# A change to a kernel

A Trainium2 kernel in raw Bass. Each change is traced through the code before it is run; then its result is given, and at the end why.

## The inputs

From the reference program:

~~~python
kernel_name = 'mk_xattn_ffn_d1_seqx_r4_6466b8'
~~~

The reference program's inputs, by name, type and shape:

~~~text
x: float32 [16, 128, 512]
ctx_2048: float32 [16, 128, 512]
L0_xattn_Wq: float32 [512, 512]
L0_xattn_Wk: float32 [128, 512]
L0_xattn_Wv: float32 [128, 512]
L0_xattn_Wfc: float32 [512, 512]
L0_xattn_bfc: float32 [512]
L0_ffn_w_gating: float32 [2, 512, 2048]
L0_ffn_w_linear: float32 [2048, 512]
~~~

## The kernel

This version passes the check below. Parts that the changes do not touch are left out, as marked.

~~~python
from contextlib import ExitStack
import concourse.bass as bass
from concourse import mybir
F32 = mybir.dt.float32
F32R = mybir.dt.float32r
F16 = mybir.dt.float16
BF16 = mybir.dt.bfloat16
FP8 = mybir.dt.float8e4
ALU = mybir.AluOpType
ACT = mybir.ActivationFunctionType
AX_X = mybir.AxisListType.X
AX_XY = mybir.AxisListType.XY
P = 128
D = 512
KT = D // P
BATCHES = 16
SEQ = 128
NB = 2
TOK = NB * SEQ
NP = BATCHES // NB
RING = 4 * NB
HEADS, GROUPS, HD = 32, 8, 16
HPG = HEADS // GROUPS
PAIRS = GROUPS // 2
# ... lines 25 to 29 left out
TILES = NB * GROUPS
# ... lines 31 to 37 left out
SUMS = NB * USES
CHUNK = 1024
MAX_ROWS = 2
SROWS = 96
SBANKS = 2 * HPG
UH = 4
UPB = HT // UH
W_KV, W_Q, W_FC, W_GATE, W_LIN = 0, 1, 3, 5, 5 + HT
CHUNKS = W_LIN + HT // 2
STAGES = 6
W_PLACE = ["q0", "q1", "q2", "st0", "st1"]
W_PLACE += ["x4", "st2", "st3", "st4", "x6", "st5", "g0", "g1"]
W_PLACE += ["st0", "st1", "st2", "st3", "st4", "st5", "st0", "st1"]
W_PLACE += ["st2", "st3", "st4", "st5", "st0", "st1", "st2", "st3"]
W_DVE = [8, 25, 26, 27, 28]
# ... lines 53 to 81 stand in the diff
IN_PROJECT = ((2, 4), (KT, 5))
BEHIND_UNIT = {2: (6, 7), 3: (8,), 4: (9, 10), 5: (11, 12), 6: (13, 14), 7: (15,)}
def up_batches(p):
    if p < 1:
        return []
    if p == 1:
        return [0, 1, 2]
    got = [NB * p - 1, NB * p]
    return got + [NB * p + 1] if p == NP - 1 else got
def units(p):
    if p == 1:
        order = ((0, 0), (1, 0), (0, 1), (1, 1), (2, 0), (2, 1), (0, 2), (1, 2), (2, 2), (0, 3), (1, 3), (2, 3))
        return list(order)
    return [(b, v) for b in up_batches(p) for v in range(UPB)]
# ... lines 96 to 101 stand in the diff
        cuts = ((0, 3, 6, 9, 12, 14, 16), (0, 3, 6, 9, 12, 16), (0, 3, 6, 9, 12, 16))
        begins = (0, 7, 13)
    elif p == NP - 1:
        cuts = ((0, 2, 2, 2, 2, 2, 5, 8, 11, 13, 16), (0, 3, 6, 7, 10, 10, 10, 12, 14, 16))
        begins = (0, 10)
    else:
        cuts = (tuple(range(0, HT + 1, 2)),) * 2
        begins = (0, GROUPS + 1)
    return [(b, at, cut) for b, at, cut in zip(got, begins, cuts)]
def units_through(p):
    return sum(len(units(r)) for r in range(p + 1))
def chain_in_e(b):
    return b == 0 or (b % NB == 1 and b < BATCHES - 1)
def early_bank(q, i, s):
    if q >= 2 and i and s in SPARE_S:
        return SPARE_BANK
    return EARLY_BANK[s] if q >= 2 and i == 0 and s < len(EARLY_BANK) else None
def bank_sequence():
    seq = [(("X", 0, 0), "G0"), (("X", 0, 1), "G1"), (("K", 0), "A0"), (("V", 0), "A1"),
           (("Q", 0, 0), "T0"), (("Q", 0, 1), "T1")]
# ... lines 122 to 129 stand in the diff
    for p in range(1, NP):
        q = p + 1
        if q < NP:
            keys += [("M", p, 1)] if p == 1 else [("K", q), ("V", q), ("M", p, 1)]
            keys += [("X", q, 0), ("X", q, 1), ("Q", q, 0), ("Q", q, 1)]
            keys += [("S", q, i, s) for i in range(NB) for s in range(SBANKS) if not early_bank(q, i, s)]
        else:
            keys += [("M", p, 1)]
    seq += [(key, f"A{n % 2}") for n, key in enumerate(keys)]
    at, last, in_front = {}, {}, {}
    for key, name in seq:
        at[key] = name
        in_front[key] = last.get(name)
        last[name] = key
    return at, in_front
BANK_AT, BANK_USER = bank_sequence()
def xattn_ffn_kernel(nc, x_d, ctx_d, w_d, bfc_d, out_d):
    ctx = ExitStack()
    with ctx:
# ... lines 149 to 154 left out
        wq = sb("wq", [P, 2, KT, D], F32R)
        wfc = sb("wfc", [P, 2, KT, D], F32R)
        wgate8 = sb("wgate8", [P, HT, KT, 2, P], FP8)
        wlin8 = sb("wlin8", [P, HT, D], FP8)
        bias = sb("bias", [P, D], F32)
# ... lines 160 to 166 left out
        xr = sb("xr", [P, RING, D], F32)
        cin = sb("cin", [P, KT, TOK], F32)
        cx = sb("cx", [P, 2, KT, TOK], F32R)
        cq = sb("cq", [P, 2, KT, TOK], F32R)
        xn = sb("xn", [P, NB, D], F32)
        khl = sb("khl", [P, 2, 2, TOK], F32R)
        kmask = sb("kmask", [P, PAIRS, 2, TOK], F32R)
        with nc.sbuf_tensor("raw", [P, PAIRS, CHUNK], F32) as raw:
            pass
        qs = sb("qs", [P, PAIRS, HPG, TOK], F32R)
        ks = sb("ks", [P, 2, PAIRS, 2, TOK], F32R)
# ... lines 178 to 187 left out
        ao = sb("ao", [P, NB, D], F32)
        aoT = sb("aoT", [P, 2, KT, P], F32R)
        xn2 = sb("xn2", [P, NB, D], FP8)
# ... lines 191 to 200 left out
        rstd1 = sb("rstd1", [P, NB], F32)
# ... lines 202 to 205 left out
        bank = [ctx.enter_context(nc.psum_tensor(f"bank{i}", [P, D], F32)) for i in range(8)]
        A, T, O, G = bank[0:2], bank[2:4], bank[4:6], bank[6:8]
        bank_named = {f"{name}{n}": pair[n] for name, pair in (("A", A), ("T", T), ("O", O), ("G", G)) for n in range(2)}
        up_bank = [(G[0], G[1]), (O[0], O[1])]
        x_in = [sem(f"x_in{r}") for r in range(RING)]
        c_in = sem("c_in")
        w_in = {name: sem(f"w_in_{name}") for name in dict.fromkeys(W_PLACE)}
# ... lines 213 to 224 left out
        stat1, mv1_ok, var1_ok, rstd1_ok, xn_ok = (
            sem("stat1"), sem("mv1_ok"), sem("var1_ok"), sem("rstd1_ok"), sem("xn_ok"))
        xT_done, xT_hi, xT_lo = sem("xT_done"), sem("xT_hi"), sem("xT_lo")
# ... lines 228 to 232 left out
        root1_ok, root2_ok = sem("root1_ok"), sem("root2_ok")
        s_done, max_ok, mT_done, mrow_ok = sem("s_done"), sem("max_ok"), sem("mT_done"), sem("mrow_ok")
        st_done, p32_ok, phi_ok, plo_ok = sem("st_done"), sem("p32_ok"), sem("phi_ok"), sem("plo_ok")
        pv_done, orec_ok, osum_ok, ao_ok = sem("pv_done"), sem("orec_ok"), sem("osum_ok"), sem("ao_ok")
        aoT_done, aoT_hi, aoT_lo, fc_done = sem("aoT_done"), sem("aoT_hi"), sem("aoT_lo"), sem("fc_done")
# ... lines 238 to 260 left out
        def chunk_free(c):
            if c < W_GATE:
                return w_lo[c], W_PARTS[c]
            return (w_cast, W_CLAMPED.index(c) + 1) if c in W_CLAMPED else (w_conv, W_DVE.index(c) + 1)
        def last_of(name):
            return max(c for c in range(CHUNKS) if W_PLACE[c] == name)
        def bank_free(key):
# ... lines 268 to 272 left out
            if kind == "X":
                return xT_lo, NB * q + key[2] + 1
            if kind == "Q":
                return q_lo, 2 * q + key[2] + 1
            if kind == "S":
                return max_ok, TILES * q + SBANKS * key[2] + key[3] + 1
            return mrow_ok, NB * q + key[2] + 1
        def bank_of(*key):
            if key[0] == "S" and early_bank(*key[1:]):
                return bank_named[early_bank(*key[1:])]
            return bank_named[BANK_AT[key]]
        def m_bank(q, i):
            return T[1] if q >= 2 and i == 0 else bank_of("M", q, i)
        def early_done(q, name):
            return TILES * q + EARLY_BANK.index(name) + 1
# ... lines 288 to 291 left out
        def chain_banks(b):
            if chain_in_e(b):
                return G[1], G[1], G[1]
            if b == BATCHES - 2:
                return G[1], G[1], T[0]
            return (G[1] if b % NB == 0 else T[0]), T[1], T[0]
        def lin_bank(b):
            if b >= BATCHES - 4:
                return A[b % 2]
            return G[0]
        block = ctx.enter_context(nc.Block())
        @block.sync
        def _(sp):
# ... lines 305 to 321 left out
            def mask_k(q):
                sp.wait_ge(k_hi, 2 * (q + 1))
                sp.wait_ge(s_done, TILES * q)
# ... lines 325 to 327 left out
            def stack_k(q, hp):
                if hp == 0:
                    sp.wait_ge(k_lo, 2 * (q + 1))
                    if q >= 2:
                        sp.wait_ge(st_done, TILES * (q - 1))
                for slot, part in enumerate((0, 0, 1)):
                    sp.dma_start(ks[32 * slot:32 * slot + 32, q % 2, hp, :, :].bitcast(F32),
                                 khl[32 * hp:32 * hp + 32, part, :, :].bitcast(F32)).then_inc(k_stacked, 16)
            def stack_q(q, hp):
# ... lines 337 to 341 left out
                if q:
                    sp.wait_ge(st_done, TILES * (q - 1) + GROUPS + 2 * (hp + 1))
                if q == 0:
                    sp.wait_ge(wk_lo, 1)
                for slot, part in enumerate((0, 1, 0)):
# ... lines 347 to 428 left out
            for r in range(RING):
                sp.wait_ge(stored[r], 16 * (BATCHES // RING))
        @block.tensor
        def _(pe):
# ... lines 433 to 439 left out
            def warm_up():
                pe.wait_ge(consts, 1)
                for _ in range(WARM):
                    pe.transpose(O[1][:, 0:P], ident[:, :], ident[:, :])
            def project_k(q, lo, hi):
                if lo == 0:
                    if q == 0:
                        pe.wait_ge(wk_lo, 1)
                    pe.wait_ge(c_lo, 2 * (q + 1))
                    take_bank("K", q)
                for k in range(lo, hi):
                    mm = three(bank_of("K", q)[:, 0:TOK], [wk[:, p, k, :] for p in range(2)],
                               [cx[:, p, k, :] for p in range(2)], k == 0, k == KT - 1)
                if hi == KT:
                    mm.then_inc(k_done, 1)
            def project_v(q, b):
                if b == 0:
                    if q == 0:
                        pe.wait_ge(*chunk_free(W_KV))
                    take_bank("V", q)
                out = bank_of("V", q)[:, 2 * P * b:2 * P * b + 2 * P]
                for k in range(KT):
                    for part in (1, 0):
                        mm = pe.matmul(out, cx[:, part, k, tok(b)], wv[:, k, :, :].rearrange("p a n -> p (a n)"),
                                       start=k == 0 and part == 1, stop=k == KT - 1 and part == 0)
                if b == NB - 1:
                    mm.then_inc(v_done, 1)
            def turn_x(q, i):
                if q == 0 and i == 0:
                    pe.wait_ge(consts, 1)
                pe.wait_ge(xn_ok, NB * q + i + 1)
                take_bank("X", q, i)
                for k in range(KT):
                    mm = pe.transpose(bank_of("X", q, i)[:, k * P:(k + 1) * P], xn[:, i, k * P:(k + 1) * P], ident[:, :])
                mm.then_inc(xT_done, 1)
            def project_q(q, j, lo, hi):
                h = j // 2
                if j == 0 and lo == 0:
                    pe.wait_ge(xT_lo, NB * q + NB)
                if j % 2 == 0 and lo == 0:
                    take_bank("Q", q, h)
                out = bank_of("Q", q, h)[:, (j % 2) * TOK:(j % 2) * TOK + TOK]
# ... lines 482 to 488 left out
            def scores(q, i, s):
# ... lines 490 to 492 left out
                if i == 0 and s % SBANKS in (0, SBANKS // 2):
                    pe.wait_ge(q_hi, 2 * q + j // 2 + 1)
                name = early_bank(q, i, s)
                if name and i:
                    before = SPARE_S.index(s)
                    if before:
                        pe.wait_ge(max_ok, TILES * q + SBANKS + SPARE_S[before - 1] + 1)
                    else:
                        pe.wait_ge(x2T_ok, NB * (q - 1) + 1)
                elif name:
                    pe.wait_ge(phi_ok, TILES * q - 1 + int(name[1]))
                else:
                    take_bank("S", q, i, s)
                pe.matmul(bank_of("S", q, i, s)[:, :], cq[:, 0, j, tok(i)], kmask[:, 2 * half:2 * half + 2, :, tok(i)],
                          start=True, stop=True).then_inc(s_done, 1)
            def turn_max(q, i):
                pe.wait_ge(max_ok, TILES * q + SBANKS * (i + 1))
                if i or q < 2:
                    take_bank("M", q, i)
# ... lines 512 to 514 left out
            def scores_t(p, n):
# ... lines 516 to 524 left out
                if n >= 2:
                    pe.wait_ge(phi_ok, TILES * p + n - 1)
                elif p >= 2:
                    if n == 0:
                        pe.wait_ge(max_ok, TILES * p + SBANKS + SPARE_S[-1] + 1)
                    else:
                        pe.wait_ge(x1_ok, NB * (p - 1) + 1)
                elif p == 1:
                    pe.wait_ge(phi_ok, TILES * p - 1 + n)
# ... lines 534 to 536 left out
            def weigh_values(p, n):
# ... lines 538 to 541 left out
                if n % 2 == 0:
                    if m >= 2 or p == 1:
                        pe.wait_ge(ao_ok, SUMS * p + m - 1)
                    elif p == 0:
                        if m:
                            pe.wait_ge(max_ok, TILES)
                    else:
                        pe.wait_ge(gelu_ok, units_through(p - 1))
                        pe.wait_ge(ff_ok, units_through(p - 1))
                pe.wait_ge(plo_ok, TILES * p + n + 1)
                for j in range(HPG):
                    c = (HPG * (n % 2) + j) * VW
                    out = O[m % 2][:, c:c + VW]
                    pe.matmul(out, plo[:, (TILES * p + n) % PBUF, j * SEQ:(j + 1) * SEQ], vt[:, p % 2, i, g, :],
                              start=True, stop=False)
                    mm = pe.matmul(out, phi[:, (TILES * p + n) % PBUF, j * SEQ:(j + 1) * SEQ], vt[:, p % 2, i, g, :],
                                   start=False, stop=True)
                mm.then_inc(pv_done, 1)
            def turn_out(b):
                p = b // NB
                if b == BATCHES - 1:
                    pe.wait_ge(x2T_ok, b)
                elif not chain_in_e(b) or b == 1:
# ... lines 565 to 570 stand in the diff
                mm.then_inc(aoT_done, 1)
            def project_out(b, lo, hi):
                if lo == 0:
                    if b == 0:
                        pe.wait_ge(*chunk_free(W_FC))
                        pe.wait_ge(*chunk_free(W_FC + 1))
                    if b == BATCHES - 1:
                        pe.wait_ge(x1_ok, b)
                    elif not chain_in_e(b) and b < BATCHES - 2:
                        pe.wait_ge(phi_ok, TILES * (b // NB + 1))
# ... lines 581 to 587 stand in the diff
                               [wfc[:, h, k, :] for h in range(2)], k == 0, k == KT - 1)
                if hi == KT:
                    mm.then_inc(fc_done, 1)
            def turn_x2(b):
                if b == 0:
                    pe.wait_ge(ident8_ok, 1)
                if chain_in_e(b):
                    pe.wait_ge(x1_ok, b + 1)
                else:
                    pe.wait_ge(phi_ok, TILES * (b // NB + 1) - 1)
                    if b // NB + 1 < NP:
                        pe.wait_ge(max_ok, early_done(b // NB + 1, "T0"))
                pe.wait_ge(xn2_ok, b + 1)
                for k in range(KT):
                    mm = pe.matmul(chain_banks(b)[2][:, k * P:(k + 1) * P], xn2[:, b % NB, k * P:(k + 1) * P], ident8[:, :],
                                   start=True, stop=True)
                mm.then_inc(x2T_done, 1)
            def up(p, k, part):
                b, v = units(p)[k]
# ... lines 607 to 618 left out
                else:
# ... lines 620 to 623 left out
                    if part and p < NP - 1:
                        pe.wait_ge(aoT_lo, NB * p + 1)
# ... lines 626 to 632 left out
            def down(b, lo, hi):
                if lo == 0:
                    pe.wait_ge(act_ok, unit_last(b) + 1)
                    if b >= BATCHES - 2:
                        pe.wait_ge(out_ok, b - 1)
                    elif b >= BATCHES - 4:
                        pe.wait_ge(mrow_ok, BATCHES)
# ... lines 640 to 680 left out
            for s in range(4, SBANKS):
                scores(0, 0, s)
            project_k(1, 0, KT)
            turn_max(0, 0)
            for b in range(NB):
                project_v(1, b)
            for p in range(NP):
                q, plan = p + 1, PLANS[p]
                chain, c_b = plan["chain"], max(0, NB * p - 1)
                early = second = 0
                for n in range(SLOTS):
                    if n < TILES:
                        scores_t(p, n)
                    for s in range(second, second + plan["second"].get(n, 0)):
                        scores(p, 1, s)
                    second += plan["second"].get(n, 0)
                    if p < 2 and n == plan["max"]:
# ... lines 698 to 704 stand in the diff
                    if n == plan["even"]:
                        turn_out(NB * p)
                    if n >= LAG and n - LAG < TILES:
                        weigh_values(p, n - LAG)
                    for b, at, cut in downs(p):
                        if at <= n < at + len(cut) - 1:
                            down(b, cut[n - at], cut[n - at + 1])
                    if q < NP:
                        prepare(q, n)
                    if p >= 2 and n == plan["max"]:
                        turn_max(p, 1)
                    for k in range(KT):
                        if n == chain["project"][k]:
                            project_out(c_b, k, k + 1)
                        if q == NP and n == EVEN_LAST["project"][k]:
                            project_out(NB * p, k, k + 1)
                    if n == chain["turn2"]:
                        turn_x2(c_b)
                    if q < NP:
                        for s in range(early, early + plan["early"].get(n, 0)):
                            scores(q, 0, s)
                        early += plan["early"].get(n, 0)
                c_b = NB * p
                for k in range(len(units(p))):
                    if p == NP - 1 and k == 4:
                        turn_out(c_b + 1)
                    if q < NP and k == M_UNIT:
                        turn_max(q, 0)
                    up(p, k, 0)
                    if k == 1 and q < NP:
                        at = 0
                        for cut, s in IN_PROJECT:
                            project_out(c_b, at, cut)
                            scores(q, *divmod(s, SBANKS))
                            at = cut
                    if k == 3:
# ... lines 741 to 747 stand in the diff
                            project_out(c_b + 1, 0, KT)
                        if k == 7:
                            down(c_b - 1, 0, HT // 2)
                            turn_x2(c_b + 1)
                            down(c_b - 1, HT // 2, HT)
            down(BATCHES - 2, 0, HT)
            down(BATCHES - 1, 0, HT)
        @block.scalar
        def _(act):
            def weight_hi(c, pairs):
                act.wait_ge(*chunk_in(c))
                for dst, src in pairs:
                    ins = act.copy(dst, src)
                ins.then_inc(w_hi, 1)
            def square_hi(c, w, h):
                weight_hi(c, [(w[:, 0, 2 * h:2 * h + 2, :], chunk_place(c).rearrange("p (k n) -> p k n", k=2))])
            def chunk_cast(c):
                act.wait_ge(w_clamp, W_CLAMPED.index(c) + 1)
                act.activation(chunk_fp8(c), chunk_place(c), ACT.Copy, saturate=False).then_inc(w_cast, 1)
            def context_hi(q, h):
                if h == 0:
                    act.wait_ge(c_in, 16 * (q + 1))
                    if q == 1:
                        act.wait_ge(v_done, 1)
                    elif q:
                        act.wait_ge(q_done, 2 * q)
                act.copy(cx[:, 0, 2 * h:2 * h + 2, :], cin[:, 2 * h:2 * h + 2, :]).then_inc(c_hi, 1)
            def keys_hi(q):
# ... lines 776 to 782 left out
                for a in range(2):
                    act.activation(khl[:, 0, a, :], bank_of("K", q)[:, 0:TOK], ACT.Identity,
# ... lines 785 to 795 left out
            def xT_high(q, i):
                act.wait_ge(xT_done, NB * q + i + 1)
                act.copy(project_source(q, 0)[:, :, tok(i)], bank_of("X", q, i)[:, :].rearrange("p (k n) -> p k n", k=KT)).then_inc(xT_hi, 1)
            def queries_hi(q, h):
# ... lines 800 to 803 left out
                act.copy(cq[:, 0, 2 * h:2 * h + 2, :],
                         bank_of("Q", q, h)[:, :].rearrange("p (j n) -> p j n", j=2)).then_inc(q_hi, 1)
# ... lines 806 to 810 left out
            def weights(p, n):
                e = TILES * p + n
# ... lines 813 to 842 left out
            def select_rows():
                act.wait_ge(consts, 1)
                sel = max_sel[SROWS:P, :, 0:1].rearrange("p (o a) n -> p o a n", o=1)
                act.copy(ks[SROWS:P, 0, :, :, :], sel.broadcast_to([P - SROWS, PAIRS, 2, TOK])).then_inc(sel_in, 1)
# ... lines 847 to 860 left out
            def stack_first(hp):
# ... lines 862 to 866 left out
                for slot, part in enumerate((0, 1, 0)):
# ... lines 868 to 874 left out
            for h in range(2):
                context_hi(0, h)
# ... lines 877 to 886 left out
            for h in range(2):
                context_hi(1, h)
# ... lines 889 to 893 left out
            values_mid(0)
            max_rows(0, 0)
            stack_max_first(0)
            keys_hi(1)
            values_half(1)
            clamped = list(W_CLAMPED)
            for p in range(NP):
                q, plan = p + 1, PLANS[p]
                chain, c_b = plan["chain"], max(0, NB * p - 1)
                for n in range(SLOTS):
                    if q == NP and n == chain["turn"]:
                        out_hi(c_b)
                    if n < TILES:
                        weights(p, n)
                    if n == plan["max"]:
# ... lines 909 to 915 stand in the diff
                    if p == 0 and n == 4:
                        values_mid(1)
                    if p < 2 and n - 2 in CLAMP_SLOTS[p]:
                        chunk_cast(clamped.pop(0))
                    if p == 0 and n in CTX_SLOTS:
                        context_hi(2, CTX_SLOTS.index(n))
                    if q < NP and n == chain["turn"]:
                        out_hi(c_b)
                    if n == plan["even"]:
                        out_hi(NB * p)
                    if n == chain["turn2"]:
                        x2_out(c_b)
                    if 1 < q < NP:
                        if n == plan["k"][1]:
                            keys_hi(q)
# ... lines 931 to 938 left out
                            if n == plan["x"][i]:
                                xT_high(q, i)
                        for h in range(2):
                            if n == plan["q"][4 * h + 3]:
                                queries_hi(q, h)
                    if p and n == TILES - 1:
                        gelu_table()
                ups = len(units(p))
                c_b = NB * p
                for k in range(ups):
                    u = units_through(p - 1) + k
                    if p == NP - 1 and k == 4:
                        out_hi(c_b + 1)
                    if q < NP and k == M_UNIT:
                        max_rows(q, 0)
# ... lines 954 to 969 stand in the diff
            def low(dst, src, high):
                return dve.tensor_tensor(dst, src, high.bitcast(F32), ALU.subtract)
            def weight_lo(c, triples):
                dve.wait_ge(w_hi, c + 1)
                for dst, src, high in triples:
                    ins = low(dst, src, high)
                ins.then_inc(w_lo[c], 1)
            def square_lo(c, w, h):
                rows = slice(2 * h, 2 * h + 2)
                weight_lo(c, [(w[:, 1, rows, :], chunk_place(c).rearrange("p (k n) -> p k n", k=2), w[:, 0, rows, :])])
            def chunk(c):
                dve.wait_ge(*chunk_in(c))
                dve.tensor_scalar(chunk_fp8(c), chunk_place(c), FP8_MAX, -FP8_MAX, ALU.min, ALU.max,
                                  saturate=False).then_inc(w_conv, 1)
            def norm_stats(q):
                for i in range(NB):
                    b = NB * q + i
                    dve.wait_ge(x_in[b % RING], 16 * (b // RING + 1))
                    dve.bn_stats(bn1[:, i, :], xr[:, b % RING, :]).then_inc(stat1, 1)
                for i in range(NB):
                    dve.wait_ge(stat1, NB * q + i + 1)
                    dve.bn_aggr(mv1[:, i, :], bn1[:, i, :]).then_inc(mv1_ok, 1)
                dve.wait_ge(mv1_ok, NB * (q + 1))
                dve.tensor_scalar(var1[:, :], mv1[:, :, 1], EPS, None, ALU.add).then_inc(var1_ok, 1)
            def root(column):
# ... lines 995 to 1004 stand in the diff
                if b == BATCHES - 2:
                    dve.wait_ge(phi_ok, TILES * NP)
                dve.tensor_copy(root_2(b), rstd2[:, b % NB:b % NB + 1]).then_inc(root2_ok, 1)
            def norm_apply_psum(q, i):
# ... lines 1009 to 1015 stand in the diff
                                  ALU.subtract, ALU.mult).then_inc(xn_ok, 1)
            def context_low(q, h):
                rows = slice(2 * h, 2 * h + 2)
                dve.wait_ge(c_hi, 2 * q + h + 1)
                low(cx[:, 1, rows, :], cin[:, rows, :], cx[:, 0, rows, :]).then_inc(c_lo, 1)
            def keys_lo(q):
                dve.wait_ge(k_hi, 2 * (q + 1))
                for a in range(2):
                    dve.scalar_tensor_tensor(khl[:, 1, a, :], bank_of("K", q)[:, 0:TOK], parity[:, a:a + 1],
                                             khl[:, 0, a, :].bitcast(F32), ALU.mult, ALU.subtract).then_inc(k_lo, 1)
            def values_sum(q):
                dve.wait_ge(v_half, q + 1)
                dve.tensor_tensor(vsum[:, :, :], bank_of("V", q)[:, :].rearrange("p (b a n) -> p b a n", b=NB, a=2)[:, :, 0, :],
                                  vhalf[:, :, :], ALU.add).then_inc(v_sum, 1)
            def xT_low(q, i):
                dve.wait_ge(xT_hi, NB * q + i + 1)
                low(project_source(q, 1)[:, :, tok(i)], bank_of("X", q, i)[:, :].rearrange("p (k n) -> p k n", k=KT),
                    project_source(q, 0)[:, :, tok(i)]).then_inc(xT_lo, 1)
            def queries_lo(q, h):
                dve.wait_ge(q_hi, 2 * q + h + 1)
                rows = slice(2 * h, 2 * h + 2)
                low(cq[:, 1, rows, :], bank_of("Q", q, h)[:, :].rearrange("p (j n) -> p j n", j=2),
                    cq[:, 0, rows, :]).then_inc(q_lo, 1)
            def maxima(q, i, s):
                j, half = divmod(s, 2)
                dve.wait_ge(s_done, TILES * q + SBANKS * i + s + 1)
                if q and s == 0:
                    dve.wait_ge(mT_done, NB * (q - 1) + i + 1)
                dst = mneg[:, i, 0:HEADS].rearrange("p (a r j) -> p a r j", a=2, r=PAIRS)
                dve.tensor_reduce(dst[:, :, 2 * half:2 * half + 2, j].rearrange("p a r -> p r a"),
                                  bank_of("S", q, i, s)[:, :].rearrange("p (r a k) -> p r a k", r=2, a=2),
                                  AX_X, ALU.max, negate=True).then_inc(max_ok, 1)
            def orec(b):
                return O[b][:, UHEADS * VW:UHEADS * VW + UHEADS].rearrange("p (h o) -> p h o", o=1)
            def sums(p, m):
                b = m % 2
                o = O[b][:, 0:UHEADS * VW].rearrange("p (h c) -> p h c", h=UHEADS)
                dve.wait_ge(pv_done, TILES * p + 2 * m + 2)
# ... lines 1054 to 1058 left out
            def divide(p, m):
# ... lines 1060 to 1064 left out
                dve.tensor_tensor(ao[:, i, u * P:(u + 1) * P].rearrange("p (h d) -> p h d", h=UHEADS),
                                  osum[:, b, :].rearrange("p (h d) -> p h d", h=UHEADS),
                                  orec(b).broadcast_to([P, UHEADS, HD]),
                                  ALU.mult).then_inc(ao_ok, 1)
            def out_lo(b):
                dve.wait_ge(aoT_hi, b + 1)
                low(aoT[:, 1, :, :], chain_banks(b)[0][:, :].rearrange("p (k n) -> p k n", k=KT), aoT[:, 0, :, :]).then_inc(aoT_lo, 1)
            def residual(b):
                i = b % NB
                x1 = xr[:, b % RING, :]
                dve.wait_ge(xb_ok, b + 1)
                dve.wait_ge(fc_done, b + 1)
                dve.tensor_tensor(x1, x1, chain_banks(b)[1][:, :], ALU.add).then_inc(x1_ok, 1)
                dve.wait_ge(x1_ok, b + 1)
                dve.bn_stats(bn2[:, i, :], x1).then_inc(stat2, 1)
                dve.wait_ge(stat2, b + 1)
                dve.bn_aggr(mv2[:, i, :], bn2[:, i, :]).then_inc(mv2_ok, 1)
                dve.wait_ge(mv2_ok, b + 1)
                dve.tensor_scalar(var2[:, i:i + 1], mv2[:, i, 1:2], EPS, None, ALU.add).then_inc(var2_ok, 1)
            def norm2_apply(b):
# ... lines 1085 to 1088 left out
                dve.tensor_scalar(xn2[:, i, :], xr[:, b % RING, :], mv2[:, i, 0:1], rstd2[:, i:i + 1],
                                  ALU.subtract, ALU.mult, saturate=False).then_inc(xn2_ok, 1)
            def norm2_apply_psum(b):
                i = b % NB
                dve.wait_ge(root2_ok, b + 1)
                if b >= NB:
                    dve.wait_ge(x2T_done, b - 1)
                dve.scalar_tensor_tensor(xn2[:, i, :], xr[:, b % RING, :], mv2[:, i, 0:1], root_2(b).broadcast_to([P, D]),
                                         ALU.subtract, ALU.mult, saturate=False).then_inc(xn2_ok, 1)
            def product(u):
                dve.wait_ge(gelu_ok, u + 1)
                dve.wait_ge(ff_ok, u + 1)
                dve.tensor_tensor(prod[:, u % 2, :], gate[:, u % 2, :], ff[:, u % 2, :], ALU.mult).then_inc(prod_ok, 1)
# ... lines 1102 to 1122 left out
            for i in range(NB):
                norm_apply(0, i)
            square_lo(W_Q, wq, 0)
            for i in range(NB):
                xT_low(0, i)
            square_lo(W_Q + 1, wq, 1)
            keys_lo(0)
            values_sum(0)
            for s in range(4):
                maxima(0, 0, s)
            for h in range(2):
                queries_lo(0, h)
            for s in range(4, SBANKS):
                maxima(0, 0, s)
            norm_stats(1)
# ... lines 1138 to 1144 stand in the diff
                q, plan = p + 1, PLANS[p]
                chain, c_b = plan["chain"], max(0, NB * p - 1)
                early = second = 0
                for n in range(SLOTS + 1):
                    m, odd = divmod(n - LAG - 1, 2)
                    for s in range(second, second + plan["second"].get(n, 0)):
                        maxima(p, 1, s)
                    second += plan["second"].get(n, 0)
                    for b, at, cut in downs(p):
                        if n == at + len(cut) - 1:
                            finish(b)
                    if q < NP and n < SLOTS:
                        for s in range(early, early + plan["m_early"].get(n, 0)):
                            maxima(q, 0, s)
                        early += plan["m_early"].get(n, 0)
                    if odd and 0 <= m < SUMS:
                        sums(p, m)
                    if n == chain["turn"] + 1:
                        out_lo(c_b)
                    if p and n == plan["even"] + 1:
# ... lines 1165 to 1170 stand in the diff
                        roots_2(c_b)
                        norm2_apply_psum(c_b)
                    if 1 < q < NP:
                        if n == plan["norm"]:
                            norm_stats(q)
                        if n == plan["k"][1] + 1:
                            keys_lo(q)
                        if n == plan["v"][1]:
                            values_sum(q)
                        if n == plan["norm"] + 1:
                            roots_1(q)
                        for i in range(NB):
                            if n == plan["norm"] + 2:
                                norm_apply_psum(q, i)
                    if q < NP:
                        for i in range(NB):
                            if n == plan["x"][i] + 1:
                                xT_low(q, i)
                        for h in range(2):
                            if n == plan["q"][4 * h + 3] + 1:
# ... lines 1191 to 1196 stand in the diff
                for k in range(len(units(p))):
                    if q < NP and k == 0:
# ... lines 1199 to 1205 stand in the diff
                            residual(c_b)
                            maxima(q, *divmod(IN_PROJECT[1][1], SBANKS))
                    if p == NP - 1 and k == 5:
                        out_lo(c_b + 1)
                    if k:
                        product(u0 + k - 1)
                    if k == 2:
                        roots_2(c_b)
                        norm2_apply_psum(c_b)
                    if k:
                        act_fp8(u0 + k - 1)
                    if p == 1 and k in DVE_UNITS:
                        chunk(late.pop(0))
                    if p == NP - 1 and k == 6:
                        residual(c_b + 1)
# ... lines 1221 to 1228 stand in the diff
                    act_fp8(u0 + len(units(p)) - 1)
            finish(BATCHES - 2)
            finish(BATCHES - 1)
        @block.gpsimd
        def _(pool):
            def norm_rstd(q):
                pool.wait_ge(var1_ok, q + 1)
                pool.tensor_tensor(rstd1[:, :], var1[:, :], half_neg[:, :], ALU.pow).then_inc(rstd1_ok, 1)
            def norm2_rstd(b):
                i = b % NB
                pool.wait_ge(var2_ok, b + 1)
                pool.tensor_tensor(rstd2[:, i:i + 1], var2[:, i:i + 1], half_neg[:, 0:1], ALU.pow).then_inc(rstd2_ok, 1)
            def context_lo(q, h):
                rows = slice(2 * h, 2 * h + 2)
                pool.wait_ge(c_hi, 2 * q + h + 1)
                pool.tensor_tensor(cx[:, 1, rows, :], cin[:, rows, :], cx[:, 0, rows, :].bitcast(F32), ALU.subtract).then_inc(c_lo, 1)
            def values_rest(q):
                pool.wait_ge(v_hi, q + 1)
                pool.tensor_tensor(vrest[:, :, :].rearrange("p b (g d) -> p b g d", g=GROUPS),
                                   vsum[:, :, :].rearrange("p b (g d) -> p b g d", g=GROUPS),
                                   vt[:, q % 2, :, :, 0:HD], ALU.subtract).then_inc(v_rest, 1)
            def values_low(q):
                pool.wait_ge(v_mid, q + 1)
                pool.tensor_tensor(vt[:, q % 2, :, :, 2 * HD:3 * HD], vrest[:, :, :].rearrange("p b (g d) -> p b g d", g=GROUPS),
                                   vt[:, q % 2, :, :, HD:2 * HD], ALU.subtract).then_inc(v_ok, 1)
            def weights_lo(p, n):
                e = TILES * p + n
                pool.wait_ge(phi_ok, e + 1)
                pool.tensor_tensor(plo[:, e % PBUF, :], p32[:, e % P32BUF, :], phi[:, e % PBUF, :],
                                   ALU.subtract).then_inc(plo_ok, 1)
            def add_bias(q, i):
# ... lines 1260 to 1262 left out
                pool.wait_ge(xn_ok, NB * q + i + 1)
                pool.tensor_tensor(x1, x1, bias[:, :], ALU.add).then_inc(xb_ok, 1)
            def weight_low(c, dst, src, high):
                pool.wait_ge(w_hi, c + 1)
                pool.tensor_tensor(dst, src, high.bitcast(F32), ALU.subtract).then_inc(w_lo[c], 1)
# ... lines 1268 to 1299 left out
            clamped = list(W_CLAMPED)
            for p in range(NP):
                q, plan = p + 1, PLANS[p]
                chain, c_b = plan["chain"], max(0, NB * p - 1)
                for n in range(SLOTS):
                    if n < TILES:
                        weights_lo(p, n)
                    if p == 0:
                        if n == 2:
                            values_rest(1)
                        if n == 5:
                            values_low(1)
                        if n == TILES:
                            for h in range(2):
                                context_lo(2, h)
                    elif q < NP:
                        if n == plan["norm"]:
                            norm_rstd(q)
                        if n == plan["v"][1] + 2:
                            values_rest(q)
                        if n == plan["v"][1] + 4:
                            values_low(q)
                    if p < 2 and n in CLAMP_SLOTS[p]:
# ... lines 1323 to 1328 stand in the diff
                if p:
                    norm2_rstd(NB * p)
                if q < NP:
                    for i in range(NB):
                        if p == 1:
                            chunk_clamp(clamped.pop(0))
                        add_bias(q, i)
                if p == 1:
                    for c in range(19, 25):
                        chunk_clamp(clamped.pop(0))
                if p and q + 1 < NP:
                    for h in range(2):
                        context_lo(q + 1, h)
            norm2_rstd(BATCHES - 1)
def kernel(**inputs):
# ... lines 1344 to 1349 left out
    ctx = host("ctx_2048").reshape(NP, TOK, KT, P).transpose(0, 3, 2, 1)
# ... lines 1351 to 1353 left out
    wfc = host("L0_xattn_Wfc").T.reshape(KT, P, D).transpose(1, 0, 2)
    gate = host("L0_ffn_w_gating").reshape(2, KT, P, HT, P).transpose(3, 2, 1, 0, 4)
    lin = host("L0_ffn_w_linear").reshape(HT // 2, 2, P, D).transpose(0, 2, 1, 3)
# ... lines 1357 to 1367 left out
    out = nc.dram_tensor("out", (BATCHES, SEQ, D), F32, kind="ExternalOutput").ap()
# ... lines 1369 to 1371 left out
~~~

## The check

Each version is built for the chip and then run in the instruction-level simulator with its race detector on. The run must end, and the outputs must be finite and agree with the reference within bounds. A version can fail by a data race, a semaphore race, a deadlock, NaN or inf, wrong values, a read of memory that it has not written, or a refusal by the build. The simulator fills memory that was never written with NaN and refuses most reads of bytes that still belong to an earlier tile.

## Change 1, to the kernel above

~~~diff
--- before.py
+++ after.py
@@ -53,29 +53,33 @@
 W_CLAMPED = [c for c in range(W_GATE, CHUNKS) if c not in W_DVE]
 CLAMP_SLOTS = ((1, 4, 7), (1, 4, 7, 10))
 CTX_SLOTS = (15, 16)
+CTX_UNITS = (5, 6)
 DVE_SLOTS = {0: (6,), 2: (1, 2)}
 DVE_UNITS = (9, 10)
+KEYS_SLOT = 5
+CAST_UNITS = {0: 1, 1: 3, 3: 1, 4: 1, 5: 1, 6: 1, 7: 1, 8: 1, 9: 1, 10: 1}
 W_PARTS = (1, 1, 1, 1, 1)
 WARM = 28
 SLOTS = TILES + LAG + 1
 ABUF = 3
 PLAN_0 = dict(max=6, k=None, v=None, x=(1, 2), q=tuple(range(3, 11)), norm=None, even=None, next_max=15,
-              second={0: 2, 1: 1, 2: 1, 3: 2, 4: 2},
+              second={0: 2, 1: 2, 3: 1, 4: 2, 5: 1},
               early={7: 1, 8: 1, 9: 1, 10: 1, 11: 1, 12: 2, 13: 1},
               m_early={8: 1, 9: 1, 10: 1, 11: 1, 12: 1, 13: 2, 14: 1},
-              chain=dict(turn=13, project=(15, 16, 17, 18), residual=19, rstd=19, norm=19, turn2=None))
+              chain=dict(turn=13, project=(15, 16, 17, 18), residual=None, rstd=None, norm=SLOTS, turn2=None))
 PLAN_1 = dict(max=5, k=(0, 1), v=(3, 4), x=(7, 8), q=tuple(range(10, 18)), norm=4, even=17, next_max=None,
               second={0: 2, 1: 2, 2: 2, 3: 2},
-              early={16: 1, 17: 1, 18: 2}, m_early={17: 1, 18: 1},
-              chain=dict(turn=4, project=(8, 9, 10, 11), residual=12, rstd=12, norm=13, turn2=15))
+              early={16: 1, 17: 1, 18: 1}, m_early={17: 1, 18: 1},
+              chain=dict(turn=6, project=(8, 9, 10, 11), residual=12, rstd=12, norm=13, turn2=15))
 PLAN = dict(max=3, k=(0, 1), v=(2, 3), x=(5, 6), q=tuple(range(8, 16)), norm=0, even=15, next_max=None, second={},
             early={16: 1, 17: 1, 18: 2}, m_early={17: 1, 18: 1},
             chain=dict(turn=0, project=(4, 5, 6, 7), residual=8, rstd=8, norm=9, turn2=13))
 PLAN_LAST = dict(PLAN, even=12, chain=dict(turn=0, project=(1, 2, 3, 4), residual=5, rstd=5, norm=6, turn2=8))
 EVEN_LAST = dict(project=(14, 15, 16, 17), residual=18)
 PLANS = [PLAN_0, PLAN_1] + [PLAN] * (NP - 3) + [PLAN_LAST]
-X2_FIRST = 3
+FIRST = dict(residual=2, rstd=2, norm=4, turn2=5)
 M_UNIT = 5
+ROOT_AT = 404
 EARLY_BANK = ("T0", "T1")
 SPARE_BANK = "T0"
 SPARE_S = (2, 5)
@@ -96,6 +100,8 @@
 UNITS = [bv for r in range(NP) for bv in units(r)]
 def unit_last(b):
     return UNITS.index((b, UPB - 1))
+def behind(p, k):
+    return (3,) if p == 1 and k == 0 else BEHIND_UNIT.get(k, ())
 def downs(p):
     got = up_batches(p - 1)
     if len(got) > 2:
@@ -122,8 +128,8 @@
     seq += [(("S", 0, 0, s), name) for s, name in enumerate(("O0", "O1", "A0", "A1", "G0", "G1", "O0", "O1"))]
     seq += [(("M", 0, 0), "T0"), (("K", 1), "A0"), (("V", 1), "A1")]
     seq += [(("S", 0, 1, s), ("G0", "O1")[s % 2]) for s in range(SBANKS)]
-    seq += [(("X", 1, 0), "A1"), (("X", 1, 1), "A0"), (("M", 0, 1), "G0"), (("Q", 1, 0), "A1"), (("Q", 1, 1), "A0")]
-    seq += [(("S", 1, 0, s), name) for s, name in enumerate(("G0", "G0", "G0", "G0", "A1", "G0", "A1", "G0"))]
+    seq += [(("X", 1, 0), "A1"), (("X", 1, 1), "G1"), (("M", 0, 1), "G0"), (("Q", 1, 0), "A1"), (("Q", 1, 1), "A0")]
+    seq += [(("S", 1, 0, s), name) for s, name in enumerate(("G0", "G1", "G0", "G1", "A1", "G0", "A1", "G0"))]
     seq += [(("M", 1, 0), "A0")]
     seq += [(("K", 2), "G0"), (("V", 2), "G0")]
     keys = [("S", 1, 1, s) for s in range(SBANKS)]
@@ -565,6 +571,8 @@
                     pe.wait_ge(x2T_ok, b)
                 elif b:
                     pe.wait_ge(ff_ok, units_through(p) - 1)
+                else:
+                    pe.wait_ge(max_ok, TILES + SBANKS // 2)
                 pe.wait_ge(ao_ok, USES * (b + 1))
                 for k in range(KT):
                     mm = pe.transpose(chain_banks(b)[0][:, k * P:(k + 1) * P], ao[:, b % NB, k * P:(k + 1) * P], ident[:, :])
@@ -581,7 +589,7 @@
                         if b // NB + 1 < NP:
                             pe.wait_ge(max_ok, early_done(b // NB + 1, "T1"))
                     pe.wait_ge(aoT_lo, b + 1)
-                    if chain_in_e(b) and b and b + 5 <= BATCHES:
+                    if chain_in_e(b) and b > 1 and b + 5 <= BATCHES:
                         pe.wait_ge(xn_ok, b + 5)
                 for k in range(lo, hi):
                     mm = three(chain_banks(b)[1][:, :], [aoT[:, h, k, :] for h in range(2)],
@@ -698,7 +706,7 @@
                         turn_max(p, 1)
                     if n == plan["next_max"]:
                         turn_max(q, 0)
-                    if p == 1 and n == X2_FIRST:
+                    if p == 1 and n == FIRST["turn2"]:
                         turn_x2(0)
                     if n == chain["turn"]:
                         turn_out(c_b)
@@ -741,7 +749,7 @@
                         turn_x2(c_b)
                     up(p, k, 1)
                     if q < NP:
-                        for s in BEHIND_UNIT.get(k, ()):
+                        for s in behind(p, k):
                             scores(q, *divmod(s, SBANKS))
                     if p == NP - 1:
                         if k == 4:
@@ -909,7 +917,7 @@
                         max_rows(p, 1)
                     if n == plan["next_max"]:
                         max_rows(q, 0)
-                    if p == 1 and n == X2_FIRST:
+                    if p == 1 and n == FIRST["turn2"]:
                         x2_out(0)
                     if p == 0 and n == 1:
                         values_hi(1)
@@ -954,16 +962,17 @@
                     gate_out(u)
                     if k == 3:
                         x2_out(c_b)
-                    if q == NP - 1 and k == ups - 1:
+                    if q in (2, NP - 1) and k == ups - 1:
                         exp_table()
                     ff_out(u)
                     if p == 1:
-                        chunk_cast(clamped.pop(0))
+                        for _ in range(CAST_UNITS.get(k, 0)):
+                            chunk_cast(clamped.pop(0))
                     if p == NP - 1 and k == 7:
                         x2_out(c_b + 1)
-                    if q + 1 < NP and k in (ups - 3, ups - 2):
-                        context_hi(q + 1, k - ups + 3)
-                if p and q < NP - 1:
+                    if q + 1 < NP and k in CTX_UNITS:
+                        context_hi(q + 1, CTX_UNITS.index(k))
+                if p > 1 and q < NP - 1:
                     exp_table()
         @block.vector
         def _(dve):
@@ -995,10 +1004,14 @@
                 return G[1][:, column:column + 1]
             def root_2(b):
                 return root(NB) if chain_in_e(b) else T[1][:, P:P + 1]
+            def root_1(q, i):
+                return O[0][:, ROOT_AT + i:ROOT_AT + i + 1] if q == 2 else root(i)
             def roots_1(q):
                 dve.wait_ge(rstd1_ok, q + 1)
-                dve.wait_ge(*((aoT_lo, NB * (q - 1)) if q >= 2 else (max_ok, 6)))
-                dve.tensor_copy(G[1][:, 0:NB], rstd1[:, :]).then_inc(root1_ok, 1)
+                if q != 2:
+                    dve.wait_ge(*((aoT_lo, NB * (q - 1)) if q > 2 else (max_ok, 6)))
+                dst = O[0][:, ROOT_AT:ROOT_AT + NB] if q == 2 else G[1][:, 0:NB]
+                dve.tensor_copy(dst, rstd1[:, :]).then_inc(root1_ok, 1)
             def roots_2(b):
                 dve.wait_ge(x1_ok, b + 1)
                 dve.wait_ge(rstd2_ok, b + 1)
@@ -1009,7 +1022,7 @@
                 dve.wait_ge(root1_ok, q)
                 dve.wait_ge(xT_done, NB * (q - 1) + i + 1)
                 dve.scalar_tensor_tensor(xn[:, i, :], xr[:, (NB * q + i) % RING, :], mv1[:, i, 0:1],
-                                         root(i).broadcast_to([P, D]), ALU.subtract, ALU.mult).then_inc(xn_ok, 1)
+                                         root_1(q, i).broadcast_to([P, D]), ALU.subtract, ALU.mult).then_inc(xn_ok, 1)
             def norm_apply(q, i):
                 dve.wait_ge(rstd1_ok, q + 1)
                 dve.tensor_scalar(xn[:, i, :], xr[:, (NB * q + i) % RING, :], mv1[:, i, 0:1], rstd1[:, i:i + 1],
@@ -1138,7 +1151,6 @@
             roots_1(1)
             for i in range(NB):
                 norm_apply_psum(1, i)
-            keys_lo(1)
             values_sum(1)
             late = list(W_DVE)
             for p in range(NP):
@@ -1165,6 +1177,11 @@
                         out_lo(NB * p)
                     if q == NP and n == EVEN_LAST["residual"]:
                         residual(NB * p)
+                    if p == 1 and n == FIRST["residual"]:
+                        residual(0)
+                    if p == 1 and n == FIRST["norm"]:
+                        roots_2(0)
+                        norm2_apply_psum(0)
                     if n == chain["residual"]:
                         residual(c_b)
                     if n == chain["norm"] + 1:
@@ -1191,6 +1208,8 @@
                                 queries_lo(q, h)
                     if odd and 0 <= m < SUMS:
                         divide(p, m)
+                    if p == 0 and n == KEYS_SLOT:
+                        keys_lo(1)
                     if n in DVE_SLOTS.get(p, ()):
                         chunk(late.pop(0))
                 u0, c_b = units_through(p - 1), NB * p
@@ -1199,7 +1218,7 @@
                         for s in range(early, sum(plan["early"].values())):
                             maxima(q, 0, s)
                     if q < NP:
-                        for s in BEHIND_UNIT.get(k - 1, ()):
+                        for s in behind(p, k - 1):
                             maxima(q, *divmod(s, SBANKS))
                         if k == 2:
                             maxima(q, *divmod(IN_PROJECT[0][1], SBANKS))
@@ -1221,8 +1240,8 @@
                         norm2_apply(c_b + 1)
                     if p == NP - 1 and k == 8:
                         finish(BATCHES - 3)
-                if q < NP and len(units(p)) - 1 in BEHIND_UNIT:
-                    for s in BEHIND_UNIT[len(units(p)) - 1]:
+                if q < NP:
+                    for s in behind(p, len(units(p)) - 1):
                         maxima(q, *divmod(s, SBANKS))
                 if p:
                     product(u0 + len(units(p)) - 1)
@@ -1323,6 +1342,8 @@
                         chunk_clamp(clamped.pop(0))
                     if n == chain["rstd"]:
                         norm2_rstd(c_b)
+                    if p == 1 and n == FIRST["rstd"]:
+                        norm2_rstd(0)
                 if p == 1:
                     for c in range(13, 17):
                         chunk_clamp(clamped.pop(0))
~~~

### Trace

1. The diff, in order.
   - Constants: `CTX_UNITS`, `KEYS_SLOT`, `CAST_UNITS`, `FIRST`, `ROOT_AT = 404`. `PLAN_0["second"]` is spread differently and batch 0's residual, rstd and norm leave p=0. `PLAN_1["early"]` loses one score and its turn goes from 4 to 6.
   - `behind(p, k)`: score 3 follows unit 0 at p=1.
   - Banks: X(1,1) moves from A0 to G1; S(1,0,1) and S(1,0,3) move from G0 to G1.
   - PE: `turn_out(0)` waits for `max_ok`; `project_out(1)` loses its `xn_ok` wait; `turn_x2(0)` runs at slot 5.
   - ACT: `x2_out(0)`, `exp_table`, casts and context copies move.
   - DVE: for q=2 the first-norm root moves to `O[0][:, 404:406]`; `keys_lo(1)` moves to slot 5 of p=0; residual and norm of batch 0 move to p=1.
   - Pool: `norm2_rstd(0)` at slot 2 of p=1.

2. LAG is not printed. The old `rstd=19` must run on Pool inside `range(SLOTS)`, and the old `norm=19` on DVE at n=20 inside `range(SLOTS + 1)`. With TILES=16 both need LAG of at least 3, and LAG=3 gives SLOTS=20. The new `norm=SLOTS` puts its trigger at 21, past DVE's last n of 20, so it never fires. `None` never equals n.

3. Counts. `second` sums to 2+2+1+2+1=8, shared by PE and DVE. S(0,1,7) goes out at slot 5, before `weigh_values(0,4)`, which waits for `max_ok` 16 at slot 8 or earlier; `weigh_values(0,2)` carries that wait at slot 5. DVE reaches maxima(0,1,7) at the head of n=5, needing no later PE work. `turn_max(0,1)` at 6 follows. For q=2, early scores are 0..2, then 3 behind unit 0, then 4 and 5 inside unit 1. DVE takes 0,1 early, 2 at k=0, 3 at k=1, 4 at k=2: the same order.

4. Is G1 free for X(1,1)? `roots_1(1)` leaves the root in G1 and both `norm_apply_psum(1, i)` read it. `turn_x(1,1)` waits for `xn_ok` 4, which is both of them, and the bank's former user S(0,0,5) is covered by `max_ok` 6. S(1,0,1) then waits for `xT_lo` 4, S(1,0,3) for S(1,0,1)'s maximum. `turn_out(0)` waits for `max_ok` 16+4=20, exactly maxima(1,0,3). G1 is closed.

5. Does moving `keys_lo(1)` starve anyone? A0's next user, Q(1,1), now has K(1) in front and first needs A0 at slot 7 of p=0. DVE runs `keys_lo(1)` at n=5; its earlier work needs PE slots up to 5 only. The place of `stack_k(1, ...)` on the SP queue is left out, so nothing is concluded from it.

6. Batch 0's chain at p=1: DVE residual at n=2, Pool rstd at n=2, DVE root and norm at n=4, PE `turn_x2(0)` at 5 behind `xn2_ok` 1, ACT `x2_out(0)` at 5, then `turn_out(1)` at 6. The engines advance without a cycle. G1 carries all of it, each handover having its semaphore. The removed `xn_ok` wait protected a G1 root that q=2 no longer keeps there.

7. Casts: 1+3+8=12, as the twelve units had before, cumulatively 1,4,4,5,6 and on to 12, never behind the old k+1. Pool clamps 13..16 before `norm2_rstd(2)`, so the three casts of unit 1 do not depend on it. `context_hi(3)` at units 5,6 waits for `q_done` 6, finished in the slots. The table load moves ahead of the last `ff_out`; the contents of that call are left out.

8. Now the root in O0. Tiles 0,1 of p=1 are weighed into O0 at PE slots 3,4; tiles 2,3 into O1 at 5,6; tile 4 into O0 again at slot 7. On DVE, n=5 runs `sums(1,0)`, which waits for `pv_done` 18, then `roots_1(2)` (norm+1=5), then `divide(1,0)` at the end of the same n. The write of the root therefore falls where PE is shut out of O0. Column 404 lies behind 8*VW+8 if VW is 49; VW is left out.

9. Are the reads shut in as well? `norm_apply_psum(2, i)` runs at n=norm+2=6, after `divide(1,0)`. That divide raises `ao_ok` to SUMS+1, which is all that `pe.wait_ge(ao_ok, SUMS * p + m - 1)` asks for m=2. The other printed wait, `plo_ok` 21, comes from Pool behind ACT's `phi_ok`. `turn_x(2,0)`, which waits for `xn_ok`, stands in `prepare` at slot 7, after `weigh_values` in that slot. `turn_out(1)` at slot 6 reaches back only to DVE n=4. So PE may write O0 for tile 4 while DVE is reading O0's columns 404 and 405 on the same partitions.

10. Do disjoint columns close it? The Trainium skill's page on PSUM says that a TensorE write and a VectorE read of one bank and quadrant collide even at disjoint columns, and that guarding goes by bank rather than by address. The old arrangement had `project_out(1)` wait for `xn_ok` 6 before writing the root's bank; no such wait stands before tile 4. Lines 538-541 and 516-524 are left out, but the diff leaves them untouched.

11. Another LAG does not help: with 4, the reads sit before the divide, but `roots_1(2)` at n=5 precedes `sums(1,0)` and writes O0 while tiles 0,1 may be in flight.

12. Weighing: scores, bank rotation, chain and casts all close. The root in O0 stays open: an unordered PE write and DVE read of one bank. Whether the two overlap in time depends on engine pace, and DVE follows its divide at once, so a check that only reports actual overlap could let it by. The forecast is a PSUM bank conflict.

Verdict before the run: it fails with a data race (chance of passing: 42 in 100).

### Result

The version failed with a data race.

~~~text
PsumBankConflict: PSUM bank conflict (core 0): PE WRITE(bank4) and the earlier DVE READ(bank4) both use PSUM bank 4, partitions 0-31, and nothing orders them: the earlier instruction is DVE instruction #113 and engine PE is only synchronized with DVE instructions through #111.
Prior Instruction I-7713 : DVE TensorScalarPtr wait:S[xT_done]>=4 out=[dt.float32@xn_set+512:[[1024, 128], [1, 512]]] in=[dt.float32@xr_set+2560:[[4096, 128], [1, 512]], dt.float32@mv1_set+2:[[4, 128], [1, 1]], dt.float32@bank4_set+405:[[512, 128], [0, 512]]] op0=AluOpType.subtract reverse0=False op1=AluOpType.mult reverse1=False apply_transpose=False is_tensor_scalar_addr=False is_scalar_tensor_tensor=True is_tensor_tensor_scan=False negate_second_output=False  update:S[xn_ok]++1
Current Instruction I-1118 :  PE Matmult wait:S[plo_ok]>=21 out=[dt.float32@bank4_set:[[512, 128], [1, 49]]] in=[dt.bfloat16@vt_set+980:[[1568, 128], [1, 49]], dt.float16@plo_set:[[2048, 128], [1, 128]]] start_tensor_calc=True stop_tensor_calc=False tile_size=(128, 128) tile_position=(0, 0) 
~~~

## Trying a fix

Steps 8 to 10 found this. Bank4 is `O[0]`, element 405 is `ROOT_AT + 1`, DVE's instruction #113 is the second `norm_apply_psum(2, i)`, and PE's `plo_ok` 21 belongs to tile 4. PE knows DVE only through #111, so tile 4 needs `xn_ok` 6.

~~~diff
--- before.py
+++ after.py
@@ -549,4 +549,6 @@
                     if m >= 2 or p == 1:
                         pe.wait_ge(ao_ok, SUMS * p + m - 1)
+                        if p == 1 and m == 2:
+                            pe.wait_ge(xn_ok, NB * (p + 2))
                     elif p == 0:
                         if m:
~~~

`xn_ok` reaches 6 only after both norms of q=2 have read columns 404 and 405, so tile 4 follows them. No cycle should arise: the norms stand at n=6, and DVE's earlier work needs `pv_done` 18 from slot 4 and Pool's root from slot 4, while the wait stands at slot 7. The remaining risk is another bank conflict or a shift in left-out copies that this first message hid. Chance of passing: 82 in 100.

The patched version passed the check.

The run confirms that `xn_ok` 6 before tile 4 closes the conflict and that no cycle or second fault follows under the check; the patched version was not run on a chip. The patch cures the fault. It gives up the overlap of tile 4, and of the PE work queued behind it, with the two norms. Issuing `divide(1, 0)` after the norms on DVE would let `ao_ok` carry the same order; that was not run.

## Why change 1 failed

The rule is that between two engines PSUM is guarded by bank and quadrant, whichever columns are touched, as the Trainium skill's page on PSUM says. Before the change the root for q=2 stood in `G[1]`, and `project_out(1)` waited for `xn_ok` 6 before it wrote there.

By the same page, actual overlap on a chip raises `PSUM_COLLISION` and mostly returns wrong data to the reader; how often it would happen here is not run.

The trace in hindsight. Steps 9 and 10 decided it, and they hold.

Step 3 is false in "`weigh_values(0,4)`, which waits for `max_ok` 16": for tile 4 m is 2, so the wait is `ao_ok` 1. Tile 2 carries `max_ok` 16, as the same sentence adds; the finding is unaffected.

Settled: the printed width 49 gives 8*49+8=400, below 404, as step 8 supposed. Step 12's doubt about overlap goes too, since the checker objects to missing order. The second read coming two instructions after the last one that PE knows fits the LAG of 3 that step 2 inferred. The patched version passed, which bears out that the rest closes under the check, as step 12 weighed it.

To carry over. When a small value is parked in spare columns of a PSUM bank, check that the next access of another engine to that bank and quadrant is ordered after the last read of that value, not merely after the bank's regular consumer.
